# A change to a kernel

A Trainium2 kernel in raw Bass. Each change is traced through the code before it is run; then its result is given, and at the end why.

## The inputs

The reference program's inputs, by name, type and shape:

~~~text
L0_attn_x: float32 [8, 512, 128]
L0_attn_W_in: float32 [128, 1056]
L0_attn_A_log: float32 [32]
L0_attn_dt_bias: float32 [32]
L0_attn_B_norm_bias: float32 [1, 64]
L0_attn_C_norm_bias: float32 [1, 64]
L0_attn_W_out: float32 [256, 128]
L0_ffn_W_r: float32 [128, 128]
L0_ffn_W_k: float32 [128, 128]
L0_ffn_W_v: float32 [128, 128]
L0_ffn_mu_r: float32 [128]
L0_ffn_mu_k: float32 [128]
~~~

## The kernel

This version passes the check below. Parts that the changes do not touch are left out, as marked.

~~~python
from contextlib import ExitStack
import numpy as np
import concourse.bass as bass
from concourse import mybir
F32 = mybir.dt.float32
F32R = mybir.dt.float32r
I32 = mybir.dt.int32
ALU = mybir.AluOpType
ACT = mybir.ActivationFunctionType
AX_X = mybir.AxisListType.X
B, T, D = 8, 512, 128
L = 64
NC_ = T // L
NQ = B // 2
NT = NC_ * NQ
H, P, R, N = 32, 8, 2, 64
DI = H * P
G3 = R + 1
O_BC, O_Z, O_X, O_S = 0, G3 * N, G3 * N + DI, G3 * N + DI + DI * R
NS = 3 * H
WCOLS = O_S + NS
AK = 8
MAX_A = 68.0 / (0.5 * L / 2)
EPS_LN, EPS_RMS = 1e-5, 1e-6
SCALE2_INV = float(N * R)
MAGIC = 1.5 * 2.0 ** 23
TWO_PI_HI = 6.28125
TWO_PI_LO = float(2 * np.pi - 6.28125)
PI_IN = 3.1415925
MOM = 6
FLAG_AT = 6
# ... lines 32 to 47 stand in the diff
        "other": ~same,
        "late": ~same & (kl > mid),
        "early": ~same & (kl <= mid),
        "hot": (kl == m) & (m < L),
# ... lines 52 to 55 left out
def build(nc, x, w_in, a_log, dt_bias, bc_bias, w_out, w_r, w_k, w_v, mu, consts, out, force_general=False):
    ctx = ExitStack()
    with ctx:
        def sb(name, *shape, dt=F32):
            return ctx.enter_context(nc.sbuf_tensor(name, list(shape), dt))
        def sem(name):
            return ctx.enter_context(nc.semaphore(name))
# ... lines 63 to 66 left out
        def wait_past(eng, semaphore, value):
            if not isinstance(value, int) or value > 0:
                eng.wait_ge(semaphore, value)
        def steps(eng, n, body, first=1):
            for k in range(first):
                body(k)
            with eng.Fori(first, n) as k:
                body(k)
        x_all = sb("x_all", 128, NT, D)
        xnT_all = sb("xnT_all", 128, NT, 128)
        o_all = sb("o_all", 128, NT, D)
        w_sb = sb("w_sb", 128, WCOLS)
        cm = sb("cm", 128, len(CONSTS), 128)
# ... lines 80 to 85 left out
        dtb_sb = sb("dtb_sb", 128, H)
        negA = sb("negA", 128, H)
        bcb_sb = sb("bcb_sb", 128, G3 * N)
        flag = sb("flag", 128, 4)
        flag_i = sb("flag_i", 128, 1, dt=I32)
        th_all = sb("th_all", 128, NT, H)
# ... lines 92 to 98 stand in the diff
        f_all = sb("f_all", 128, NT, H)
        w2_all = sb("w2_all", 128, NT, 2, H)
        cs_all = sb("cs_all", 128, NT, 4 * H)
        ost_all = sb("ost_all", 128, NT, 6)
        ysq_all = sb("ysq_all", 128, NT, 1)
# ... lines 104 to 110 stand in the diff
        bank = [ps(n) for n in range(3)]
        scores = ctx.enter_context(nc.psum_tensor("scores", [128, R, 512], F32))
        bank += [scores[:, r, :] for r in range(R)] + [ps(n) for n in range(5, 8)]
        def c_(name):
            return cm[:, CONSTS.index(name), :]
        s_x = [sem(f"x_loaded{k}") for k in range(4)]
        s_w, s_wp = sem("w_scalars_loaded"), sem("w_in_loaded")
        s_w2 = sem("other_weights_loaded")
# ... lines 119 to 135 stand in the diff
        mdt = sb("mdt", 128, NT)
        def scratch(n):
            return o_all[:].rearrange("p t d -> p (t d)")[:, n * NT * H:(n + 1) * NT * H]\
                .rearrange("p (t h) -> p t h", h=H)
        pre3 = scratch(0)
        turns = scratch(1)
        ang = scratch(2)
# ... lines 143 to 148 stand in the diff
            return w2_all[:, bass.ds(n, 1)].rearrange("p t a h -> p (t a h)")
        def half(h):
            return slice(64 * h, 64 * h + 64)
        def carries(i):
            return not isinstance(i, int) or i < NT - NQ
        def flat(buf):
            return buf[:].rearrange("p t h -> p (t h)")
        x_hi = sb("x_hi", 128, 2, 128, dt=F32R)
        x_lo = sb("x_lo", 128, 2, 128, dt=F32R)
        w_hi = sb("w_hi", 128, O_S, dt=F32R)
        w_lo = sb("w_lo", 128, O_S, dt=F32R)
        s_split = sem("w_split")
# ... lines 161 to 163 left out
        zs = sb("zs", 128, NQ, DI)
        junk = sb("junk", 128, G3 * N)
        junk_y = sb("junk_y", 128, DI)
        msb = sb("msb", 128, 2, R)
        mse = sb("mse", 128, R)
# ... lines 169 to 175 left out
        sp = sb("sp", 128, DI)
        y = sb("y", 128, 2, DI)
        yt = sb("yt", 128, 2, 128)
        oh = sb("oh", 128, 128)
        xk = sb("xk", 128, DI * R)
# ... lines 181 to 187 stand in the diff
        G = {n: sem("g_" + n) for n in ("oh x1k fk_ps fk_sb s1 y_ps yk p_ps st zero own".split())}
        fst = sb("fst", 128, 2 * NQ, 6)
        fmo = sb("fmo", 128, 6, 2 * NQ)
# ... lines 191 to 207 left out
        C = {n: sem("c_" + n) for n in cnames}
        s_mix = sem("mixing_weights")
        stored = sem("stored")
        fac_v, fac_p = sem("factors_vector"), sem("factors_pool")
# ... lines 212 to 223 left out
        def moments(dve, stats, mo, n, chain, base, eps):
            n = n if isinstance(n, slice) else slice(0, n)
            even, odd = stats[:, n, 1], stats[:, n, 4]
            nc.vector.tensor_tensor(mo[:, 0, n], even, odd, ALU.add).then_inc(chain, 1)
            nc.vector.tensor_tensor(mo[:, 1, n], even, odd, ALU.subtract).then_inc(chain, 1)
            nc.vector.tensor_tensor(mo[:, 2, n], stats[:, n, 2], stats[:, n, 5], ALU.add).then_inc(chain, 1)
            dve.wait_ge(chain, base + 2)
            nc.vector.tensor_tensor(mo[:, 3, n], mo[:, 1, n], mo[:, 1, n], ALU.mult).then_inc(chain, 1)
            dve.wait_ge(chain, base + 4)
            nc.vector.scalar_tensor_tensor(out=mo[:, 4, n], in0=mo[:, 3, n], scalar=float(D // 4),
                                           in1=mo[:, 2, n], op0=ALU.mult, op1=ALU.add).then_inc(chain, 1)
            dve.wait_ge(chain, base + 5)
            nc.vector.tensor_scalar(mo[:, 5, n], mo[:, 4, n], 1.0 / D, float(eps), ALU.mult, ALU.add).then_inc(chain, 1)
        block = ctx.enter_context(nc.Block())
        @block.sync
        def _(sp_):
            for c in range(NC_):
# ... lines 241 to 255 stand in the diff
                    sp_.dma_start(
                        out.rearrange("(q h) (c l) d -> h c l q d", h=2, l=L)[h, bass.ds(c, 1)]
                        .rearrange("a l q d -> (a l) q d"),
                        o_all[64 * h:64 * h + 64, bass.ds(c * NQ, NQ)]).then_inc(stored, 16)
# ... lines 260 to 284 stand in the diff
                    pool.wait_ge(S["x_ps"], n - 1)
                    pool.wait_ge(S["zbc_ps"], n - 1)
                nc.gpsimd.tensor_tensor(x_lo[:, par], at(xnT_all, n), x_hi[:, par].bitcast(F32),
# ... lines 288 to 307 stand in the diff
                if not isinstance(n, int) or n >= 2:
                    pool.wait_ge(S["xg_ready"], n - 1)
                if isinstance(n, int) and n == 0:
                    pool.wait_ge(S["weights"], 2)
                nc.gpsimd.tensor_tensor(wx[:, par].rearrange("p a (h r) -> p (a h) r", r=R),
                                        w2_of(n).unsqueeze(2).broadcast_to([128, 2 * H, R]),
                                        rb[:, par].unsqueeze(1).broadcast_to([128, 2 * H, R]),
                                        ALU.mult).then_inc(S["w_ready"], 1)
# ... lines 316 to 328 left out
            def factors(c):
                cols = slice(c * 2 * NQ, (c + 1) * 2 * NQ)
                nc.gpsimd.tensor_tensor(tokc[:, 7, cols], tokc[:, 6, cols], halfn[:, 0:2 * NQ],
                                        ALU.pow).then_inc(fac_p, 1)
            def step(n, q, general):
                if within(n + 3) and not (isinstance(n, int) and n + 3 < 2):
                    lower_part(n + 3, (q + 3) % 2)
                if within(n + 2):
                    early(n + 2, q % 2)
                    decayed_z(n + 2, (q + 2) % NQ)
                if not general and within(n) and carries(n):
                    state(n, q)
                if isinstance(n, int) and 0 <= n - (NT - NQ) < NC_ // 2 - 1:
                    pool.wait_ge(fac_v, FAC_POW)
                    factors(n - (NT - NQ))
                if isinstance(n, int) and n == NT - 1:
                    pool.wait_ge(C["mom"], MOM)
                    rstd2(0)
            def rstd2(k):
                wait_past(pool, C["normed"], k * NQ)
                nc.gpsimd.tensor_tensor(frs[:, 0:NQ], fmo[:, 5, 0:NQ], halfn[:, 0:NQ], ALU.pow).then_inc(C["pow"], 1)
# ... lines 350 to 378 left out
            def chunk(k, par):
# ... lines 380 to 389 left out
                if isinstance(k, int) and k == 1:
                    pool.wait_ge(fac_v, 2 * FAC_POW)
# ... lines 392 to 394 left out
        def _(act):
            act.wait_ge(s_a, 32)
            nc.scalar.activation(negA[:], negA[:], ACT.Exp).then_inc(s2, 1)
            def copy_in(n, par):
                if not isinstance(n, int) or n >= 2:
# ... lines 400 to 436 stand in the diff
                nc.scalar.activation(dt, dt, ACT.Ln).then_inc(s2, 1)
            act.wait_ge(prep, FLAG_AT)
            nc.scalar.activation(halfpi[:, 1:2], halfpi[:, 0:1], ACT.Exp).then_inc(s_warm, 1)
            for j in range(2):
                act.wait_ge(p2, P_CUM[j])
                nc.scalar.activation(ec_all[:, 16 * j:16 * j + 16].rearrange("p t h -> p (t h)"), bank[4 + j][:],
                                     ACT.Exp, scale=flag[:, 0:1]).then_inc(s2, 1)
                nc.scalar.activation(eg_all[:, 16 * j:16 * j + 16].rearrange("p t h -> p (t h)"), bank[4 + j][:],
                                     ACT.Exp, scale=flag[:, 1:2]).then_inc(s2, 1)
# ... lines 446 to 453 left out
            def cos_sin(j, slots=range(4)):
                t = slice(16 * j, 16 * j + 16)
                act.wait_ge(v2, ANG_AT[j])
                for slot in slots:
                    src, scale, bias = ((turns, -1.0, halfpi[:, 0:1]), (ang_in, -1.0, 0.0), (ang_in, 1.0, 0.0),
                                        (turns, -1.0, halfpi[:, 0:1]))[slot]
                    nc.scalar.activation(cs_all[:, t, slot * H:slot * H + H], src[:, t], ACT.Sin, scale=scale,
                                         bias=bias).then_inc(s2, 1)
            cos_sin(0)
# ... lines 463 to 468 stand in the diff
                    cols = slice(2 * r * N, (2 * r + 1) * N)
                    nc.scalar.activation(junk[:, cols], bank[0][:, cols], ACT.Square,
# ... lines 471 to 484 stand in the diff
                                     ACT.Copy).then_inc(S["t_sb"], 1)
            def late_yt(i):
                act.wait_ge(S["yt_ps"], i + 1)
                act.wait_ge(S["o_ps"], i)
                nc.scalar.activation(yt[:].rearrange("p k m -> p (k m)"), bank[6][:, 0:DI], ACT.Copy).then_inc(S["yt_sb"], 1)
# ... lines 490 to 494 left out
            def late_o(i):
                act.wait_ge(S["o_ps"], i + 1)
                nc.scalar.activation(at(o_all, i), bank[6][:, DI:DI + D], ACT.Copy).then_inc(S["o_sb"], 1)
            def step(n, q):
# ... lines 499 to 505 stand in the diff
                if within(n - 1):
# ... lines 507 to 512 stand in the diff
            act.wait_ge(S["st_zero"], 2)
            for n in range(-2, NQ):
                step(n, n % NQ)
# ... lines 516 to 567 left out
                    nc.scalar.activation(ka[:], kr[:], ACT.Square).then_inc(C["k_act"], 1)
            chunks(act, chunk)
        @block.tensor
# ... lines 571 to 592 stand in the diff
                pe.wait_ge(S["x_lo"], n + 1)
                pe.wait_ge(S["z_silu"], n)
                for k, (a, b) in enumerate(parts):
                    mm = nc.tensor.matmul(bank[0][:, 0:O_X], a[:, par], b[:, 0:O_X], start=(k == 0), stop=(k == 2))
                mm.then_inc(S["zbc_ps"], 1)
            def project_x(n, par):
                pe.wait_ge(S["x_hi"], n + 1)
                pe.wait_ge(S["x_lo"], n + 1)
                pe.wait_ge(S["xg_ready"], n)
# ... lines 602 to 609 stand in the diff
            lf = la_all[:].rearrange("p t h -> p (t h)")
            E = NQ * H
            for j in range(2):
# ... lines 613 to 620 stand in the diff
                nc.tensor.matmul(bank[2 + j][:], c_("late"), lf[:, 512 * j:512 * j + 512], start=True, stop=False)
                nc.tensor.matmul(bank[2 + j][:, 0:w], c_("early"), lf[:, 512 * j + E:512 * j + E + w], start=False,
                                 stop=True).then_inc(p2, 1)
            def angle_sums(j):
                pe.wait_ge(v2, MT_AT)
                nc.tensor.matmul(bank[6 + j][:], c_("tri"), mt[:, 512 * j:512 * j + 512], start=True, stop=False)
                pe.wait_ge(v2, PRE_AT - NC_ // 2 * (1 - j))
                nc.tensor.matmul(bank[6 + j][:], c_("ones"), pre[:, 512 * j:512 * j + 512], start=False,
                                 stop=True).then_inc(p2, 1)
# ... lines 630 to 635 stand in the diff
                for k in range(2):
                    mm = nc.tensor.transpose(bank[2][:, 128 * k:128 * k + 128],
                                             turned_bc[:, q, k:k + 2].rearrange("p g n -> p (g n)"), c_("ident"))
                mm.then_inc(S["t_ps"], 1)
# ... lines 640 to 645 stand in the diff
                                              bt[half(r), par, 1 - r, half(h)], start=True, stop=True)
                mm.then_inc(S["sg_ps"], 1)
            def rx(buf, r):
                return buf.rearrange("p (h r e) -> p r h e", r=R, e=P)[:, r]
            def new_state(r, q, x):
                for h in range(2):
                    mm = nc.tensor.matmul(bank[5][half(1 - h), 0:DI], turned_bc[half(h), q, 2 * r], rx(x, r)[half(h)],
                                          start=(r == 0), stop=(r == R - 1))
                return mm
            def from_state(par, state, stop):
                for h in range(2):
                    mm = nc.tensor.matmul(bank[7][half(h), 0:DI], bt[half(1 - h), par, h, half(h)], state[half(1 - h)],
                                          start=True, stop=stop)
                return mm
            def within_chunk(a, r, x, start, stop):
                for h in range(2):
                    mm = nc.tensor.matmul(bank[7][half(h), 0:DI], sg[half(h), a, r], rx(x, r)[half(h)], start=start,
# ... lines 663 to 690 left out
                    nc.tensor.matmul(scores[:, 1, 0:1], c_("ident"), one[:], start=True, stop=True)
# ... lines 692 to 717 left out
            def y_turn(i, par):
                pe.wait_ge(S["y_ready"], i + 1)
                pe.wait_ge(S["o_sb"], i)
                for k in range(2):
                    mm = nc.tensor.transpose(bank[6][:, k * 128:k * 128 + 128], y[:, par, k * 128:k * 128 + 128],
                                             c_("ident"))
                mm.then_inc(S["yt_ps"], 1)
            def y_out(i):
                pe.wait_ge(S["yt_sb"], i + 1)
                for k in range(2):
                    mm = nc.tensor.matmul(bank[6][:, DI:DI + D], yt[:, k], wo_sb[:, k], start=(k == 0), stop=(k == 1))
                mm.then_inc(S["o_ps"], 1)
            def step(n, general):
                q, par, other = n % NQ, n % 2, (n + 1) % 2
                if 0 < n + 1 < NT:
                    project_x(n + 1, other)
                if n + 1 < NT:
                    turn(n + 1, (n + 1) % NQ)
                if n + 2 < NT:
                    project_bc(n + 2, par)
                if within(n) and not general:
                    inter(n, q, par)
                if within(n - 1):
                    y_turn(n - 1, other)
                if within(n):
                    (mix_general if general else mix)(n, q, par)
                if n + 1 < NT:
                    score(n + 1, other)
# ... lines 746 to 752 stand in the diff
            pe.wait_ge(prep, FLAG_AT)
            pe.wait_ge(s2, F_AT)
# ... lines 755 to 759 left out
            def chunk(k, par):
                if has(k):
                    wait_past(pe, C["shifted"], k)
                    for q in range(NQ):
                        pe.wait_ge(C["normed"], k * NQ + q + 1)
                        mm = nc.tensor.transpose(bank[0][:, q * 128:q * 128 + 128], xn2[:, q], c_("ident"))
                    mm.then_inc(C["tr_ps"], 1)
                if has(k, 1):
                    pe.wait_ge(C["k_act"], k)
                    wait_past(pe, C["f"], (k - 1) * NQ)
                    for q in range(NQ):
                        mm = nc.tensor.matmul(bank[3][:, q * D:q * D + D], ka[:, q * 128:q * 128 + 128], wv_half[:],
# ... lines 772 to 784 left out
                for q in range(NQ):
                    nc.tensor.matmul(bank[2][:, q * D:q * D + D], cur[:, q * 128:q * 128 + 128], w_cur[:, 1],
                                     start=True, stop=False)
                    mm = nc.tensor.matmul(bank[2][:, q * D:q * D + D], prev[:, q * 128:q * 128 + 128], w_prev[:, 1],
                                          start=False, stop=True)
                mm.then_inc(C["r_ps"], 1)
# ... lines 791 to 793 left out
        def _(dve):
            vec = nc.vector
            def first_stats(k):
# ... lines 797 to 825 stand in the diff
            vec.tensor_scalar(flag[:, 0:1], flag[:, 2:3], -1.0 if force_general else MAX_A, None, ALU.is_le)\
                .then_inc(prep, 1)
# ... lines 828 to 831 left out
            vec.memset(halfpi[:, 0:1], float(np.pi / 2)).then_inc(prep, 1)
            dve.wait_ge(s_w2, 16 * 6)
            vec.tensor_scalar(one_less_mu[:], mu_sb[:], -1.0, 1.0, ALU.mult, ALU.add).then_inc(s_mix, 1)
# ... lines 835 to 841 left out
            def link(ins, value=None):
                chain[0] += 1
                ins.then_inc(v2, 1)
                assert value in (None, chain[0]), (value, chain[0])
# ... lines 846 to 859 stand in the diff
                link(vec.tensor_scalar(dt, dt, 1e-4, 0.5, ALU.max, ALU.min), CLIP_AT - 1 + j)
            for j in range(2):
                dve.wait_ge(v2, CLIP_AT - 1 + j)
                link(vec.tensor_tensor(la_all[:, tiles_of(j)], dt_all[:, tiles_of(j)],
# ... lines 864 to 870 stand in the diff
            for c in range(1, NC_):
                dve.wait_ge(v2, chain[0])
                n = link(vec.tensor_tensor(pre3[:, NQ * c:NQ * c + NQ], pre3[:, NQ * c - NQ:NQ * c],
                                           th_all[:, NQ * c - NQ:NQ * c], ALU.add))
            assert n == PRE_AT, n
            def whole_turns(j):
                cols = cols_of(j)
                tf, af = flat(turns)[:, cols], flat(ang)[:, cols]
                dve.wait_ge(p2, P_ANG[j])
# ... lines 880 to 894 left out
            def cosine_angles(j):
                af = flat(ang)[:, cols_of(j)]
                vec.scalar_tensor_tensor(out=flat(turns)[:, cols_of(j)], in0=af, scalar=-1.0, in1=af, op0=ALU.mult,
                                         op1=ALU.max).then_inc(v2, 1)
# ... lines 899 to 902 left out
            cosine_angles(0)
            chain[0] = ANG_AT[0]
# ... lines 905 to 912 stand in the diff
                vec.tensor_tensor(bc[:], bank[0][:, 0:G3 * N], bcb_sb[:], ALU.mult).then_inc(S["bc_ready"], 1)
            def rotations(n, q):
                dve.wait_ge(S["bc_ready"], n + 1)
                vec.tensor_tensor(rot[:], bc[:].rearrange("p (g a n) -> p g a n", g=G3, a=2).unsqueeze(3)
                                  .broadcast_to([128, G3, 2, 2, H]),
                                  at(cs_all, n).rearrange("p (a j n) -> p a j n", a=2, j=2).unsqueeze(1)
                                  .broadcast_to([128, G3, 2, 2, H]), ALU.mult).then_inc(S["rotated"], 1)
                dve.wait_ge(S["rotated"], n + 1)
# ... lines 921 to 950 left out
            def tokens_general(i, q, par):
# ... lines 952 to 954 left out
                def token(t):
                    n = i * L + t
                    hot = cm[:, CONSTS.index("hot"), bass.ds(t, 1) if not isinstance(t, int) else slice(t, t + 1)]
                    wait_past(dve, G["fk_ps"], n)
                    vec.tensor_scalar(oh[:], c_("other"), hot, None, ALU.mult).then_inc(G["oh"], 1)
# ... lines 960 to 975 left out
                    vec.tensor_tensor(st[:, q], bank[5][:, 0:DI], sk[:], ALU.add).then_inc(G["st"], 1)
                steps(dve, L, token, first=1 if isinstance(i, int) and i == 0 else 0)
                dve.wait_ge(G["yk"], (i + 1) * L)
            def stats(i):
                vec.bn_stats(at(ost_all, i), at(o_all, i)).then_inc(S["ost_done"], 1)
            def factor_terms(t, base):
                moments(dve, ost_all, tokc, t, fac_v, base, 0.0)
# ... lines 983 to 992 stand in the diff
                    i = k * NQ + q
                    mm = vec.scalar_tensor_tensor(out=x_all[:, i], in0=o_all[:, i], scalar=tokc[:, 7, i:i + 1],
                                                  in1=x_all[:, i], op0=ALU.mult, op1=ALU.add)
                mm.then_inc(C["x1_first"], 1)
            def stats2(k):
                for q in range(NQ):
                    vec.bn_stats(fst[:, q], at(x_all, k * NQ + q)).then_inc(C["stats"], 1)
# ... lines 1000 to 1012 left out
            def step(n, q, general):
                if within(n - 1):
                    if general:
                        tokens_general(n - 1, (q - 1) % NQ, (q + 1) % 2)
                    elif carries(n - 1):
                        state(n - 1, (q - 1) % NQ)
                    gated(n - 1, (q - 1) % NQ, (q + 1) % 2, general)
                if within(n):
                    mask(n)
                if within(n - 3):
                    dve.wait_ge(S["o_sb"], n - 2)
                    stats(n - 3)
                if isinstance(n, int) and n == NT - NQ:
                    dve.wait_ge(S["ost_done"], NT - 2 * NQ)
                    dve.wait_ge(S["ysq_done"], NT - 2 * NQ)
                    factor_terms(slice(0, NT - 2 * NQ), 0)
                if isinstance(n, int) and n == NT - 3:
                    residual(0)
                if isinstance(n, int) and n == NT - 2:
                    dve.wait_ge(C["x1_first"], 1)
                    stats2(0)
                if isinstance(n, int) and n == NT - 1:
                    dve.wait_ge(C["stats"], NQ)
                    moments(dve, fst, fmo, NQ, C["mom"], 0, EPS_LN)
                if isinstance(n, int) and n == NT:
                    norm_bias(0)
                    residual(1)
                    dve.wait_ge(C["x1_first"], 2)
                    stats2(1)
                if within(n + 1):
                    weighted_x(n + 1, (q + 1) % 2, 0)
                if within(n + 2) and not (isinstance(n, int) and n == -2):
                    biased(n + 2)
                if within(n + 1):
                    weighted_x(n + 1, (q + 1) % 2, 1)
                if within(n + 2):
                    rotations(n + 2, (q + 2) % NQ)
# ... lines 1050 to 1146 left out
~~~

## The check

Each version is built for the chip and then run in the instruction-level simulator with its race detector on. The run must end, and the outputs must be finite and agree with the reference within bounds. A version can fail by a data race, a semaphore race, a deadlock, NaN or inf, wrong values, a read of memory that it has not written, or a refusal by the build. The simulator fills memory that was never written with NaN and refuses most reads of bytes that still belong to an earlier tile. The race detector takes semaphore waits and drains, with what follows from them, as order. Queue order serves between TensorE's matmuls and transposes, except in the row-tile case below; on another engine it does not order a compute instruction's write after an earlier compute instruction's read, whatever the distance. It also counts as data races, when nothing orders them, two engines on one PSUM bank and 32-partition quadrant, reads included; two matmuls from different row tiles of one tiling mode into one bank and quadrant; and two Pool instructions in which different Q7 cores both read or both write the same 16 partitions, the cores being counted from each operand's start partition. A wait on an engine's compute instruction covers its earlier compute instructions. Most reads of SBUF or PSUM bytes last written under another tensor's name are refused, padding included.

## Change 1, to the kernel above

~~~diff
--- before.py
+++ after.py
@@ -32,16 +32,21 @@
 S_A, S_LN, S_CUM, F_AT, TABLES_AT = 1, 3, 7, 10, 19
 MIN_AT, SIG_AT, CLIP_AT, LA_AT, DTSUM_AT, MT_AT, PRE_AT = 2, 3, 5, 7, 8, 9, 17
 ANG_AT = (23, 29)
-G_AT, B_AT, WSUM_AT = 2, 5, 6
+G_AT, B_AT = 2, 4
+P_NEXT = (7, 8)
+FIRST_MOM = 5
 P_CUM, P_DECAY, P_ANG = (1, 2), (3, 5), (4, 6)
 FAC_POW = MOM + 3
-CONSTS = ["ident", "masks", "tri", "ones", "centre", "other", "late", "early", "hot"]
+CONSTS = ["ident", "centring", "shift", "edge", "masks", "tri", "ones", "centre", "other", "late", "early", "hot"]
 def constants():
     k, m = np.arange(128)[:, None], np.arange(128)[None, :]
     same, kl, ml = k // L == m // L, k % L, m % L
     mid = L // 2 - 1
     mats = {
         "ident": k == m,
+        "centring": (k == m) - 1.0 / D,
+        "shift": same & (kl == ml + 1),
+        "edge": same & (kl == 0) & (ml == L - 1),
         "masks": np.where(m < L, kl < ml, kl == ml),
         "tri": same & (kl <= ml),
         "ones": same,
@@ -92,7 +97,7 @@
         dt_all = sb("dt_all", 128, NT, H)
         g_all = sb("g_all", 128, NT, H)
         b_all = sb("b_all", 128, NT, H)
-        bnext = sb("bnext", 128, NT, H)
+        s_all = sb("s_all", 128, NT, NS)
         la_all = sb("la_all", 128, NT, H)
         ec_all = sb("ec_all", 128, NT, H)
         eg_all = sb("eg_all", 128, NT, H)
@@ -104,7 +109,10 @@
         csq_all = sb("csq_all", 128, NT, 1)
         tokc = sb("tokc", 128, 8, NT)
         halfn = sb("halfn", 128, 8)
-        epst = sb("epst", 128, 4)
+        rs_all = sb("rs_all", 128, NT)
+        eps_all = sb("eps_all", 128, NT)
+        w_s = sb("w_s", 128, NS)
+        rsn = sb("rsn", 128, 2)
         one = sb("one", 128, 1)
         def ps(n):
             return ctx.enter_context(nc.psum_tensor(f"bank{n}", [128, 512], F32))
@@ -119,17 +127,15 @@
         s_a = sem("decay_inputs_loaded")
         s_c, s_c2 = sem("identity_loaded"), sem("consts_loaded")
         s_ones = sem("fills_done")
-        s_bn = sem("next_b_shifted")
         prep = sem("prep_vector")
         bn8 = sb("bn8", 128, 2, AK, 6)
-        mo8 = sb("mo8", 128, 2, 6, AK)
-        mean8 = sb("mean8", 128, 2, AK)
-        rs8 = sb("rs8", 128, 2, AK)
-        xn8 = sb("xn8", 128, AK, D)
-        xt8 = sb("xt8", 128, AK, 128)
-        a_st, a_mo, a_me, a_rs, a_xn, a_tr, a_ev, a_mm, a_sm, a_kept, a_dt, a_exp = (sem(n) for n in (
-            "a_stats", "a_moments", "a_means", "a_rstd", "a_normed", "a_transposed", "a_evacuated", "a_projected",
-            "a_lam_theta", "a_kept", "a_dt", "a_exp"))
+        mo8 = sb("mo8", 128, 2, 5, AK)
+        a_st, a_mo, a_rs, a_tr, a_ev, a_mm, a_scaled, a_tanh, a_dt, a_exp = (sem(n) for n in (
+            "a_stats", "a_moments", "a_rstd", "a_transposed", "a_evacuated", "a_projected", "a_scaled", "a_tanh",
+            "a_dt", "a_exp"))
+        s_eps = sem("eps_scaled")
+        s_ws, s_wc, s_whi = sem("w_scalars_centred"), sem("w_in_centred"), sem("w_high")
+        TURN_BANKS = (0, 1, 4, 5)
         v2, s2, p2, g2 = (sem("tables_" + n) for n in ("vector", "scalar", "tensor", "pool"))
         s_warm = sem("exp_table_loaded")
         halfpi = sb("halfpi", 128, 2)
@@ -143,6 +149,8 @@
         ang_in = scratch(3)
         def within(n):
             return not isinstance(n, int) or 0 <= n < NT
+        def of_tile(buf, n):
+            return buf[:, n:n + 1] if isinstance(n, int) else buf[:, bass.ds(n, 1)]
         def w2_of(n):
             if isinstance(n, int):
                 return w2_all[:, n].rearrange("p a h -> p (a h)")
@@ -181,7 +189,7 @@
         fk = sb("fk", 128, H)
         sk = sb("sk", 128, DI)
         yk = sb("yk", 128, DI)
-        names = ("x_hi x_lo zbc_ps x_ps bc_ready rotated bc_turned x_silu z_silu sq_done mse_ready rb_ready w_ready "
+        names = ("x_hi x_lo zbc_ps x_ps bc_ready rotated bc_turned rs_now x_silu z_silu sq_done mse_ready rb_ready w_ready "
                  "zec_ready x1_ready xg_ready t_ps t_sb sg_ps sg_ready p_ps p_added st_ready inter_ps y_ps y_ready ysq_done "
                  "yt_ps yt_sb o_ps o_sb ost_done st_zero weights").split()
         S = {n: sem(n) for n in names}
@@ -241,15 +249,11 @@
                 for h in range(2):
                     sp_.dma_start(x_all[64 * h:64 * h + 64, NQ * c:NQ * c + NQ, :],
                                   x.rearrange("(q h) (c l) d -> h c l q d", h=2, l=L)[h, c]).then_inc(s_x[c // 2], 16)
-            sp_.dma_start(cm[:, 1:], consts[:, 128:].rearrange("p (n m) -> p n m", m=128)).then_inc(s_c2, 16)
             sp_.dma_start(w_sb[:, 0:O_S], w_in[:, 0:O_S]).then_inc(s_wp, 16)
+            sp_.dma_start(cm[:, 2:], consts[:, 256:].rearrange("p (n m) -> p n m", m=128)).then_inc(s_c2, 16)
             for dst, src in ((wo_sb[:], w_out.rearrange("(k p) n -> p k n", p=128)), (wr_sb[:], w_r), (wk_sb[:], w_k),
                              (wv_sb[:], w_v), (mu_sb[:], mu), (bcb_sb[:], bc_bias.partition_broadcast(128))):
                 sp_.dma_start(dst, src).then_inc(s_w2, 16)
-            sp_.wait_ge(g2, B_AT)
-            for h in range(2):
-                sp_.dma_start(bnext[64 * h:64 * h + L - 1], b_all[64 * h + 1:64 * h + L]).then_inc(s_bn, 16)
-                sp_.dma_start(bnext[64 * h + L - 1:64 * h + L, 0:NT - NQ], b_all[64 * h:64 * h + 1, NQ:]).then_inc(s_bn, 16)
             with sp_.Fori(0, NC_) as c:
                 sp_.wait_ge(C["outv"], (c + 1) * NQ)
                 for h in range(2):
@@ -260,25 +264,19 @@
             sp_.wait_ge(stored, 2 * 16 * NC_)
         @block.gpsimd
         def _(pool):
-            pool.dma_start(cm[:, 0], consts[:, 0:128]).then_inc(s_c, 16)
+            pool.dma_start(cm[:, 0:2], consts[:, 0:256].rearrange("p (n m) -> p n m", m=128)).then_inc(s_c, 16)
             pool.dma_start(w_sb[:, O_S:], w_in[:, O_S:]).then_inc(s_w, 16)
             pool.dma_start(negA[:], a_log.partition_broadcast(128)).then_inc(s_a, 16)
             pool.dma_start(dtb_sb[:], dt_bias.partition_broadcast(128)).then_inc(s_a, 16)
             nc.gpsimd.memset(halfn[:], -0.5).then_inc(s_ones, 1)
-            nc.gpsimd.memset(epst[:], EPS_RMS).then_inc(s_ones, 1)
             nc.gpsimd.memset(one[:], 1.0).then_inc(s_ones, 1)
             nc.gpsimd.memset(st[:], 0.0).then_inc(S["st_zero"], 1)
             nc.gpsimd.memset(curT[:, 1], 0.0).then_inc(S["st_zero"], 1)
-            pool.wait_ge(s_ones, 3)
+            pool.wait_ge(s_ones, 2)
             for k in range(NT // AK):
-                pool.wait_ge(a_mo, (k + 1) * MOM)
-                if k >= 2:
-                    pool.wait_ge(a_xn, (k - 1) * AK)
-                nc.gpsimd.tensor_tensor(rs8[:, k % 2], mo8[:, k % 2, 5, :], halfn[:, 0:AK], ALU.pow).then_inc(a_rs, 1)
-            pool.wait_ge(s_wp, 16)
-            nc.gpsimd.tensor_copy(w_hi[:], w_sb[:, 0:O_S]).then_inc(s_split, 1)
-            pool.wait_ge(s_split, 1)
-            nc.gpsimd.tensor_tensor(w_lo[:], w_sb[:, 0:O_S], w_hi[:].bitcast(F32), ALU.subtract).then_inc(s_split, 1)
+                pool.wait_ge(a_mo, (k + 1) * FIRST_MOM)
+                nc.gpsimd.tensor_tensor(rs_all[:, k * AK:k * AK + AK], eps_all[:, k * AK:k * AK + AK], halfn[:, 0:AK],
+                                        ALU.pow).then_inc(a_rs, 1)
             def lower_part(n, par):
                 pool.wait_ge(S["x_hi"], n + 1)
                 if not isinstance(n, int) or n >= 2:
@@ -288,20 +286,20 @@
                                         ALU.subtract).then_inc(S["x_lo"], 1)
             lower_part(0, 0)
             lower_part(1, 1)
+            pool.wait_ge(v2, PRE_AT)
             for j in range(2):
                 t = slice(16 * j, 16 * j + 16)
-                pool.wait_ge(v2, CLIP_AT - 1 + j)
                 nc.gpsimd.tensor_tensor(g_all[:, t], b_all[:, t], dt_all[:, t], ALU.mult).then_inc(g2, 1)
-            nc.gpsimd.memset(bnext[:, NT - NQ:], 0.0).then_inc(g2, 1)
             for j in range(2):
                 t = slice(16 * j, 16 * j + 16)
                 pool.wait_ge(g2, 1 + j)
                 nc.gpsimd.tensor_tensor(b_all[:, t], dt_all[:, t], g_all[:, t], ALU.subtract).then_inc(g2, 1)
-            pool.wait_ge(s_bn, 4 * 16)
-            nc.gpsimd.tensor_tensor(bnext[:], bnext[:], g_all[:], ALU.add).then_inc(g2, 1)
             def early(n, par):
                 pool.wait_ge(S["sq_done"], n + 1)
-                nc.gpsimd.tensor_tensor(mse[:], msb[:, par], epst[:, 0:R], ALU.add).then_inc(S["mse_ready"], 1)
+                if isinstance(n, int) and n == 0:
+                    pool.wait_ge(s_eps, 1)
+                nc.gpsimd.tensor_tensor(mse[:], msb[:, par], of_tile(eps_all, n).broadcast_to([128, R]), ALU.add)\
+                    .then_inc(S["mse_ready"], 1)
                 pool.wait_ge(S["mse_ready"], n + 1)
                 nc.gpsimd.tensor_tensor(rb[:, par], mse[:], halfn[:, 0:R], ALU.pow).then_inc(S["rb_ready"], 1)
                 pool.wait_ge(S["rb_ready"], n + 1)
@@ -400,37 +398,35 @@
                     act.wait_ge(S["x_ps"], n - 1)
                     act.wait_ge(S["zbc_ps"], n - 1)
                     act.wait_ge(S["x_lo"], n - 1)
+                if isinstance(n, int) and n < 2:
+                    act.wait_ge(a_ev, 1)
                 nc.scalar.activation(x_hi[:, par], at(xnT_all, n), ACT.Copy).then_inc(S["x_hi"], 1)
-            def lam_theta(k, j):
-                act.wait_ge(a_mm, k * 2 + j + 1)
-                ps = bank[2 + j][:, 0:4 * NS].rearrange("p (t s) -> p t s", t=4)
-                t = bass.ds(k * AK + 4 * j, 4)
-                nc.scalar.activation(b_all[:, t], ps[:, :, H:2 * H], ACT.Tanh, scale=0.5).then_inc(a_sm, 1)
-                nc.scalar.activation(th_all[:, t], ps[:, :, 2 * H:], ACT.Copy).then_inc(a_sm, 1)
+            def evacuate(n):
+                act.wait_ge(a_tr, n + 1)
+                nc.scalar.activation(xnT_all[:, 4 * n:4 * n + 4], bank[TURN_BANKS[n % 4]][:], ACT.Copy).then_inc(a_ev, 1)
+            def tanh_lam(k):
+                act.wait_ge(a_scaled, 2 * (k + 1))
+                t = slice(k * AK, k * AK + AK)
+                nc.scalar.activation(b_all[:, t], s_all[:, t, H:2 * H], ACT.Tanh, scale=0.5).then_inc(a_tanh, 1)
             def exp_dt(k):
-                act.wait_ge(a_dt, (k + 1) * 2)
-                dt = dt_all[:, bass.ds(k * AK, AK)]
+                act.wait_ge(a_dt, k + 1)
+                dt = dt_all[:, k * AK:k * AK + AK]
                 nc.scalar.activation(dt, dt, ACT.Exp).then_inc(a_exp, 1)
-            def first_phase(k):
-                for j in range(2):
-                    act.wait_ge(a_tr, k * 2 + j + 1)
-                    wait_past(act, a_mm, k * 2 + j - 1)
-                    wait_past(act, a_kept, k * 2 + j - 1)
-                    nc.scalar.activation(xt8[:, 4 * j:4 * j + 4], bank[j][:], ACT.Copy).then_inc(a_ev, 1)
-                def keep(j):
-                    act.wait_ge(a_ev, k * 2 + j + 1)
-                    nc.scalar.activation(xnT_all[:, bass.ds(k * AK + 4 * j, 4)], xt8[:, 4 * j:4 * j + 4],
-                                         ACT.Copy).then_inc(a_kept, 1)
-                keep(0)
-                keep(1)
-                if not (isinstance(k, int) and k == 0):
-                    exp_dt(k - 1)
-                lam_theta(k, 0)
-                lam_theta(k, 1)
-            steps(act, NT // AK, first_phase)
+            act.wait_ge(s_ws, 1)
+            nc.scalar.activation(w_s[:], bank[6][:, 0:NS], ACT.Copy).then_inc(s_ws, 1)
+            for n in range(2 * NT // AK):
+                evacuate(n)
+                if n in (4, 6):
+                    tanh_lam(n // 2 - 2)
+                    exp_dt(n // 2 - 2)
+            for j in range(2):
+                act.wait_ge(s_wc, j + 1)
+                nc.scalar.activation(w_hi[:, 480 * j:480 * j + 480], bank[6 + j][:, 0:480], ACT.Copy).then_inc(s_whi, 1)
             copy_in(0, 0)
             copy_in(1, 1)
-            exp_dt(NT // AK - 1)
+            for k in (2, 3):
+                tanh_lam(k)
+                exp_dt(k)
             for j in range(2):
                 act.wait_ge(v2, MIN_AT - 1 + j)
                 dt = dt_all[:, 16 * j:16 * j + 16]
@@ -463,6 +459,7 @@
             def squares(n, par):
                 act.wait_ge(S["bc_ready"], n + 1)
                 if not isinstance(n, int) or n >= 2:
+                    act.wait_ge(S["x_silu"], n - 1)
                     act.wait_ge(S["rb_ready"], n - 1)
                 act.wait_ge(S["sq_done"], n)
                 for r in range(R):
@@ -471,14 +468,18 @@
                                          scale=float(N) ** -0.5, accum_out=msb[:, par, r:r + 1])
                 nc.scalar.activation(junk[:, N:2 * N], bank[0][:, N:2 * N], ACT.Square, scale=float(N) ** -0.5,
                                      accum_out=at(csq_all, n)).then_inc(S["sq_done"], 1)
-            def x_gate(n):
+            def rstd_of(n, par):
+                nc.scalar.activation(rsn[:, par:par + 1], of_tile(rs_all, n), ACT.Copy).then_inc(S["rs_now"], 1)
+            def x_gate(n, par):
+                act.wait_ge(S["rs_now"], n + 1)
                 act.wait_ge(S["x_ps"], n + 1)
-                nc.scalar.activation(bank[1][:], bank[1][:], ACT.Silu).then_inc(S["x_silu"], 1)
+                nc.scalar.activation(bank[1][:], bank[1][:], ACT.Silu, scale=rsn[:, par:par + 1]).then_inc(S["x_silu"], 1)
             def z_gate(n, q):
-                act.wait_ge(S["zbc_ps"], n + 1)
+                act.wait_ge(S["rs_now"], n + 1)
                 if not isinstance(n, int) or n >= NQ:
                     act.wait_ge(S["y_ready"], n - NQ + 1)
-                nc.scalar.activation(zs[:, q], bank[0][:, O_Z:O_Z + DI], ACT.Silu).then_inc(S["z_silu"], 1)
+                nc.scalar.activation(zs[:, q], bank[0][:, O_Z:O_Z + DI], ACT.Silu, scale=rsn[:, q % 2:q % 2 + 1])\
+                    .then_inc(S["z_silu"], 1)
             def turned(n, par):
                 act.wait_ge(S["t_ps"], n + 1)
                 nc.scalar.activation(bt[:, par].rearrange("p g m -> p (g m)"), bank[2][:, 0:2 * 128],
@@ -499,7 +500,7 @@
                 if within(n - 2):
                     late_o(n - 2)
                 if within(n + 1):
-                    x_gate(n + 1)
+                    x_gate(n + 1, (q + 1) % 2)
                     turned(n + 1, (q + 1) % 2)
                 if within(n + 3) and not (isinstance(n, int) and n + 3 < 2):
                     copy_in(n + 3, (q + 3) % 2)
@@ -507,6 +508,7 @@
                     late_yt(n - 1)
                 if within(n + 2):
                     squares(n + 2, q % 2)
+                    rstd_of(n + 2, q % 2)
                     z_gate(n + 2, (q + 2) % NQ)
                 if within(n - 1):
                     late_ysq(n - 1, (q + 1) % 2)
@@ -571,22 +573,34 @@
         def _(pe):
             pe.wait_ge(s_c, 16)
             pe.wait_ge(s_w, 16)
-            def first_phase(k):
-                for j in range(2):
-                    wait_past(pe, a_ev, k * 2 + j - 1)
-                    for t in range(4 * j, 4 * j + 4):
-                        pe.wait_ge(a_xn, k * AK + t + 1)
-                        mm = nc.tensor.transpose(bank[j][:, (t % 4) * 128:(t % 4) * 128 + 128], xn8[:, t], c_("ident"))
-                    mm.then_inc(a_tr, 1)
-                for j in range(2):
-                    pe.wait_ge(a_ev, k * 2 + j + 1)
-                    wait_past(pe, a_sm, (k * 2 + j - 1) * 2)
-                    wait_past(pe, a_dt, k * 2 + j - 1)
-                    for t in range(4 * j, 4 * j + 4):
-                        mm = nc.tensor.matmul(bank[2 + j][:, (t % 4) * NS:(t % 4) * NS + NS], xt8[:, t], w_sb[:, O_S:],
-                                              start=True, stop=True)
-                    mm.then_inc(a_mm, 1)
-            steps(pe, NT // AK, first_phase)
+            nc.tensor.matmul(bank[6][:, 0:NS], c_("centring"), w_sb[:, O_S:], start=True, stop=True).then_inc(s_ws, 1)
+            def turn_x(n):
+                pe.wait_ge(s_x[n // 2], 64)
+                wait_past(pe, a_ev, n - 3)
+                for t in range(4 * n, 4 * n + 4):
+                    mm = nc.tensor.transpose(bank[TURN_BANKS[n % 4]][:, (t % 4) * 128:(t % 4) * 128 + 128], x_all[:, t],
+                                             c_("ident"))
+                mm.then_inc(a_tr, 1)
+            def project_scalars(n):
+                pe.wait_ge(a_ev, n + 1)
+                wait_past(pe, a_scaled, n - 1)
+                for t in range(4 * n, 4 * n + 4):
+                    mm = nc.tensor.matmul(bank[2 + n % 2][:, (t % 4) * NS:(t % 4) * NS + NS], xnT_all[:, t], w_s[:],
+                                          start=True, stop=True)
+                mm.then_inc(a_mm, 1)
+            def centre_w(j):
+                pe.wait_ge(s_wp, 16)
+                nc.tensor.matmul(bank[6 + j][:, 0:480], c_("centring"), w_sb[:, 480 * j:480 * j + 480], start=True,
+                                 stop=True).then_inc(s_wc, 1)
+            turn_x(0)
+            turn_x(1)
+            pe.wait_ge(s_ws, 2)
+            for n in range(2 * NT // AK):
+                if n + 2 < 2 * NT // AK:
+                    turn_x(n + 2)
+                project_scalars(n)
+            for j in range(2):
+                centre_w(j)
             parts = ((x_hi, w_hi), (x_hi, w_lo), (x_lo, w_hi))
             def project_bc(n, par):
                 pe.wait_ge(S["x_hi"], n + 1)
@@ -602,8 +616,8 @@
                 for k, (a, b) in enumerate(parts):
                     mm = nc.tensor.matmul(bank[1][:], a[:, par], b[:, O_X:O_S], start=(k == 0), stop=(k == 2))
                 mm.then_inc(S["x_ps"], 1)
+            pe.wait_ge(s_whi, 2)
             pe.wait_ge(s_split, 2)
-            pe.wait_ge(a_ev, 2 * NT // AK)
             project_x(0, 0)
             project_bc(0, 0)
             pe.wait_ge(s_c2, 16)
@@ -613,8 +627,7 @@
                 pe.wait_ge(v2, LA_AT - 1 + j)
                 nc.tensor.matmul(bank[4 + j][:], c_("centre"), lf[:, 512 * j:512 * j + 512], start=True,
                                  stop=True).then_inc(p2, 1)
-            pe.wait_ge(a_sm, 4 * NT // AK)
-            pe.wait_ge(a_dt, 2 * NT // AK)
+            pe.wait_ge(a_scaled, 2 * NT // AK)
             mt, pre = flat(th_all), flat(pre3)
             def decay_to_next(j):
                 w = 512 if j == 0 else 512 - E
@@ -630,6 +643,16 @@
             for j in range(2):
                 decay_to_next(j)
                 angle_sums(j)
+            bf, gf = flat(b_all), flat(g_all)
+            for j in range(2):
+                w = 512 if j == 0 else 512 - E
+                pe.wait_ge(g2, B_AT)
+                pe.wait_ge(s2, S_CUM)
+                nc.tensor.matmul(bank[4 + j][:], c_("shift"), bf[:, 512 * j:512 * j + 512], start=True, stop=False)
+                nc.tensor.matmul(bank[4 + j][:, 0:w], c_("edge"), bf[:, 512 * j + E:512 * j + E + w], start=False,
+                                 stop=False)
+                nc.tensor.matmul(bank[4 + j][:], c_("ident"), gf[:, 512 * j:512 * j + 512], start=False,
+                                 stop=True).then_inc(p2, 1)
             def turn(n, q):
                 pe.wait_ge(S["bc_turned"], n + 1)
                 pe.wait_ge(S["t_sb"], n)
@@ -640,6 +663,8 @@
             def score(n, par):
                 pe.wait_ge(S["t_sb"], n + 1)
                 pe.wait_ge(S["sg_ready"], n)
+                if n == 0:
+                    pe.wait_ge(S["weights"], 2)
                 for r in range(R):
                     for h in range(2):
                         mm = nc.tensor.matmul(scores[half(h), r, 0:L], bt[half(r), par, r, half(h)],
@@ -746,7 +771,9 @@
                 if within(n - 1):
                     y_out(n - 1)
             def tiles(general):
-                for n in range(-1, NT + 1):
+                step(-1, general)
+                pe.wait_ge(S["weights"], 4)
+                for n in range(NT + 1):
                     step(n, general)
             pe.wait_ge(s_w2, 16 * 6)
             pe.wait_ge(s_split, 2)
@@ -797,29 +824,41 @@
                 dve.wait_ge(s_x[k], 64)
                 for t in range(AK):
                     vec.bn_stats(bn8[:, k % 2, t], x_all[:, k * AK + t]).then_inc(a_st, 1)
+                st8, mo, base = bn8[:, k % 2], mo8[:, k % 2], k * FIRST_MOM
                 dve.wait_ge(a_st, (k + 1) * AK)
-                moments(dve, bn8[:, k % 2], mo8[:, k % 2], AK, a_mo, k * MOM, EPS_LN)
-                vec.tensor_scalar(mean8[:, k % 2], mo8[:, k % 2, 0, :], 0.5, None, ALU.mult).then_inc(a_me, 1)
-            def biased_dt(k):
-                for j in range(2):
-                    t = slice(k * AK + 4 * j, k * AK + 4 * j + 4)
-                    dve.wait_ge(a_sm, 2 * (k * 2 + j + 1))
-                    vec.tensor_tensor(dt_all[:, t], bank[2 + j][:, 0:4 * NS].rearrange("p (t s) -> p t s", t=4)[:, :, 0:H],
-                                      dtb_sb[:].unsqueeze(1).broadcast_to([128, 4, H]), ALU.add).then_inc(a_dt, 1)
+                vec.tensor_tensor(mo[:, 0], st8[:, :, 1], st8[:, :, 4], ALU.subtract).then_inc(a_mo, 1)
+                vec.tensor_tensor(mo[:, 1], st8[:, :, 2], st8[:, :, 5], ALU.add).then_inc(a_mo, 1)
+                dve.wait_ge(a_mo, base + 1)
+                vec.tensor_tensor(mo[:, 2], mo[:, 0], mo[:, 0], ALU.mult).then_inc(a_mo, 1)
+                dve.wait_ge(a_mo, base + 3)
+                vec.scalar_tensor_tensor(out=mo[:, 3], in0=mo[:, 2], scalar=float(D // 4), in1=mo[:, 1], op0=ALU.mult,
+                                         op1=ALU.add).then_inc(a_mo, 1)
+                dve.wait_ge(a_mo, base + 4)
+                vec.tensor_scalar(eps_all[:, k * AK:k * AK + AK], mo[:, 3], 1.0 / D, float(EPS_LN), ALU.mult, ALU.add)\
+                    .then_inc(a_mo, 1)
+            def scaled(k):
+                dve.wait_ge(a_rs, k + 1)
+                for n in (2 * k, 2 * k + 1):
+                    t = slice(4 * n, 4 * n + 4)
+                    dve.wait_ge(a_mm, n + 1)
+                    vec.tensor_tensor(s_all[:, t], bank[2 + n % 2][:, 0:4 * NS].rearrange("p (t s) -> p t s", t=4),
+                                      rs_all[:, t].unsqueeze(2).broadcast_to([128, 4, NS]), ALU.mult).then_inc(a_scaled, 1)
+                t = slice(k * AK, k * AK + AK)
+                dve.wait_ge(a_scaled, 2 * k + 2)
+                vec.tensor_tensor(dt_all[:, t], s_all[:, t, 0:H], dtb_sb[:].unsqueeze(1).broadcast_to([128, AK, H]),
+                                  ALU.add).then_inc(a_dt, 1)
             first_stats(0)
             dve.wait_ge(s_a, 32)
             for k in range(NT // AK):
                 if k + 1 < NT // AK:
                     first_stats(k + 1)
-                dve.wait_ge(a_me, k + 1)
-                dve.wait_ge(a_rs, k + 1)
-                if k >= 1:
-                    dve.wait_ge(a_tr, k * 2)
-                for t in range(AK):
-                    vec.tensor_scalar(xn8[:, t], x_all[:, k * AK + t], mean8[:, k % 2, t:t + 1], rs8[:, k % 2, t:t + 1],
-                                      ALU.subtract, ALU.mult).then_inc(a_xn, 1)
-                if k >= 1:
-                    biased_dt(k - 1)
+                if k == NT // AK - 1:
+                    for j in range(2):
+                        dve.wait_ge(s_whi, j + 1)
+                        cols = slice(480 * j, 480 * j + 480)
+                        vec.tensor_tensor(w_lo[:, cols], bank[6 + j][:, 0:480], w_hi[:, cols].bitcast(F32), ALU.subtract)\
+                            .then_inc(s_split, 1)
+                scaled(k)
             dve.wait_ge(s2, S_A)
             vec.tensor_reduce(flag[:, 2:3], negA[:], AX_X, ALU.max).then_inc(prep, 1)
             dve.wait_ge(prep, 1)
@@ -846,14 +885,14 @@
                 return chain[0]
             tiles_of = lambda j: slice(16 * j, 16 * j + 16)
             for j in range(2):
-                if j == 1:
-                    biased_dt(NT // AK - 1)
                 dve.wait_ge(a_exp, 2 * j + 2)
                 dt = dt_all[:, tiles_of(j)]
                 link(vec.tensor_scalar(dt, dt, 1e9, 1.0, ALU.min, ALU.add), MIN_AT - 1 + j)
-            dve.wait_ge(a_sm, 4 * NT // AK)
+            dve.wait_ge(a_tanh, NT // AK)
             link(vec.tensor_scalar(b_all[:], b_all[:], 0.5, 0.5, ALU.mult, ALU.add), SIG_AT)
             dve.wait_ge(v2, SIG_AT)
+            dve.wait_ge(a_rs, NT // AK)
+            vec.tensor_scalar(eps_all[:], eps_all[:], EPS_RMS, None, ALU.mult).then_inc(s_eps, 1)
             for j in range(2):
                 dve.wait_ge(s2, S_LN - 1 + j)
                 dt = dt_all[:, tiles_of(j)]
@@ -864,7 +903,7 @@
                                        negA[:].unsqueeze(1).broadcast_to([128, 16, H]), ALU.mult), LA_AT - 1 + j)
             link(vec.tensor_reduce(mdt[:], dt_all[:], AX_X, ALU.add))
             dve.wait_ge(v2, LA_AT + 1)
-            link(vec.scalar_tensor_tensor(out=th_all[:], in0=th_all[:], scalar=1.0 / H,
+            link(vec.scalar_tensor_tensor(out=th_all[:], in0=s_all[:, :, 2 * H:], scalar=1.0 / H,
                                           in1=mdt[:].unsqueeze(2).broadcast_to([128, NT, H]), op0=ALU.mult,
                                           op1=ALU.mult), MT_AT)
             link(vec.memset(pre3[:, 0:NQ], 0.0))
@@ -905,8 +944,9 @@
             def token_weights(j):
                 t = tiles_of(j)
                 dve.wait_ge(s2, S_CUM)
-                dve.wait_ge(g2, WSUM_AT)
-                vec.tensor_tensor(w2_all[:, t, 0], bnext[:, t], eg_all[:, t], ALU.mult).then_inc(S["weights"], 1)
+                dve.wait_ge(p2, P_NEXT[j])
+                vec.tensor_tensor(w2_all[:, t, 0], bank[4 + j][:].rearrange("p (t h) -> p t h", h=H), eg_all[:, t],
+                                  ALU.mult).then_inc(S["weights"], 1)
                 vec.tensor_tensor(w2_all[:, t, 1], g_all[:, t], eg_all[:, t], ALU.mult).then_inc(S["weights"], 1)
             def biased(n):
                 dve.wait_ge(S["zbc_ps"], n + 1)
@@ -983,10 +1023,10 @@
                 dve.wait_ge(fac_v, base + MOM)
                 vec.scalar_tensor_tensor(out=tokc[:, 1, t], in0=ysq_all[:, t, 0], scalar=EPS_LN, in1=tokc[:, 5, t],
                                          op0=ALU.mult, op1=ALU.add).then_inc(fac_v, 1)
-                vec.tensor_scalar(tokc[:, 2, t], csq_all[:, t, 0], EPS_RMS, EPS_LN * EPS_RMS * SCALE2_INV, ALU.add,
-                                  ALU.mult).then_inc(fac_v, 1)
+                vec.tensor_tensor(tokc[:, 2, t], csq_all[:, t, 0], eps_all[:, t], ALU.add).then_inc(fac_v, 1)
                 dve.wait_ge(fac_v, base + MOM + 2)
-                vec.tensor_tensor(tokc[:, 6, t], tokc[:, 1, t], tokc[:, 2, t], ALU.add).then_inc(fac_v, 1)
+                vec.scalar_tensor_tensor(out=tokc[:, 6, t], in0=tokc[:, 2, t], scalar=EPS_LN * EPS_RMS * SCALE2_INV,
+                                         in1=tokc[:, 1, t], op0=ALU.mult, op1=ALU.add).then_inc(fac_v, 1)
             def residual(k):
                 dve.wait_ge(fac_p, k // 2 + 1)
                 for q in range(NQ):
~~~

### Trace

1. The diff in order.
- Constants: B_AT 5→4, P_NEXT=(7,8), FIRST_MOM=5; matrices centring, shift and edge join `cm`.
- Buffers: out go bnext, epst, mean8, rs8, xn8, xt8. In come s_all, rs_all, eps_all, w_s, rsn; mo8 shrinks to 5 rows.
- Semaphores: s_ws, s_wc, s_whi, s_eps, a_scaled, a_tanh, rs_now. Turn banks are 0, 1, 4, 5.
- SP: the bnext DMAs go; cm is loaded as 0:2 (Pool queue) and 2: (SP).
- Pool: rs_all by pow, no weight split, b/g after PRE_AT, `early` adds eps_all.
- ACT: evacuates straight to xnT_all, writes w_s and w_hi, `rstd_of`, scaled gates, a new wait in `squares`.
- PE: transposes raw x_all, projects with w_s, centres the weights, sums next-b in banks 4 and 5, waits on weights.
- DVE: shorter moments, `scaled`, w_lo, eps_all times EPS_RMS, token_weights from PSUM, factor terms.

2. Constants. `centring`=I−1/D is symmetric, so `centring.T @ w` removes each column's mean and raw x times it equals centred x times w. Indices are 0 ident, 1 centring, 2 shift. PE waits `s_c` 16 for 0:2, and `s_c2` 16 precedes every use of shift and edge. Both loads are single DMAs on their own semaphores.

3. Space. Added: s_all 32·96·4=12288, cm 1536, w_s 384, rs_all and eps_all 256, rsn 8. Removed: bnext, xn8 and xt8 12288, plus about 200. Growth is near 2 KiB, and the total cannot be formed because allocations are left out.

4. First moments. Per k, increments are 1 difference, 2 sum, 3 square, 4 fused, 5 eps_all. The waits base+1, +3, +4 cover mo[0]; mo[1] and mo[2]; mo[3]. Pool waits (k+1)·5. At k=2 bn8[0] and mo8[0] are rewritten after k=1's own a_mo waits, which cover k=0's readers.

5. Could the first phase deadlock? PE: turn 0, turn 1, then for n turn(n+2), project(n).
- turn(4) reuses bank 0 and waits a_ev 1; turn(7) waits a_ev 4.
- project(2) waits a_scaled 1; project(7) waits a_ev 8 and a_scaled 6, the latter given by scaled(2).
- ACT at n=4 runs tanh_lam(0), needing a_scaled 2, thus a_mm 2; project(0) and project(1) need only a_ev 2. At n=6 it needs a_scaled 4, thus project(3), which needs a_ev 4.
- DVE at k=3 waits s_whi before scaled(3). centre_w follows project(7), which needs scaled(2), already issued. ACT has by then only evacuate(7) left ahead of w_hi.
No cycle appears.

6. Banks in that phase. Banks 2 and 3: project(n) waits n−1, so n−2 has been read. Bank 6: w_s is copied out before `s_ws` 2, and centre_w(0) follows. DVE reads bank 6 after `s_whi` 1, while ACT reads bank 7. `angle_sums` comes after `s_split` 2, so both banks are free. decay_to_next waits a_scaled 8. Banks 0, 1, 4 and 5 are covered by a_ev 8. The PSUM collision rule of the Trainium skill's PSUM page is thus respected.

7. Is s_ws met by different increments? Wait 1 can only be met by PE's increment, since ACT's follows that wait. It closes.

8. Split operands: w_hi columns 0:480 and 480:960 cover O_S=960. The PSUM read by ACT is legal, and w_lo takes one PSUM and one SBUF input on DVE, which the Trainium skill's PSUM page allows. PE waits s_whi 2 and s_split 2. copy_in(0) and (1) wait a_ev 1 (tiles 0–3); later ones wait x_ps, behind PE's a_ev 8.

9. eps_all in place: the write waits a_rs 4, so Pool's pow reads are over. Pool's `early(0)` waits s_eps 1 and later tiles follow it. factor_terms reads it on DVE after ysq_done 24, which lies behind rb and hence s_eps. The factor keeps its count: MOM+1, +2, +3=FAC_POW.

10. Values: B and C stay unscaled by rstd. rsqrt(raw²+EPS_RMS·(var+EPS_LN)) is exactly the RMS factor after rstd. x and z take rstd through `scale`. csq and its eps scale with the same square as ysq and o's variance, so the output ratio is unchanged. s_all feeds dt, tanh and theta, all after rs_all.

11. rsn: does rstd_of(n+2) overwrite a slot still being read? At tile 2 (step 0), `squares` waits x_silu 1, which is x_gate(0), issued in step −1; z_gate(0) was issued in step −2, so the wait covers it. Mid-run, tile 17 waits x_silu 16, i.e. x_gate(15). Tile 31 waits 30, x_gate(29). Parities agree: tile n uses n%2 in all three calls. RAW is held by rs_now n+1. rs_all comes to ACT through bc_ready, after DVE's a_rs 4. z_gate lost its zbc_ps wait; `squares` just before waited bc_ready n+1, and `biased` waited zbc_ps n+1.

12. Next-b. g2 is 1, 2 for g and 3, 4 for b; PE waits 4. p2 counts: centre 1, 2; decay and angle 3, 4, 5, 6; next 7, 8. S_CUM 7 means all four ec/eg reads of banks 4 and 5 ended. For j=0 edge takes columns 128:640 (w=512); for j=1 640:1024 (w=384). Row l=63 receives row 0 of tile +4, and the last chunk gets g alone. The first matmul of each group covers the whole bank with start, and the rest add.

13. Are banks 4 and 5 overwritten before token_weights reads them? bank[4] is scores[1]: score(0) waits weights 2, which includes j=0's read. Bank 5 is first written in step 0, after weights 4, which includes j=1's read. Could weights 4 hang? step(−1) does turn(0), project_bc(1), score(0) first, so DVE's steps −2 and −1 are served. The calls of token_weights are in left-out lines; the printed lines show no cycle.

14. Removed waits: bnext's s_bn, a_kept and a_sm go with their buffers. Pool's b and g now wait v2 17, above CLIP and SIG. The a_exp, a_tanh and prep waits have matching producers. th_all is now fully written from s_all before its read.

15. Forecast: nothing found fails. The riskiest new access is rsn's two-slot reuse, closed by `act.wait_ge(S["x_silu"], n - 1)`; next is bank 5's read, closed by weights 4. Residual doubt lies in left-out lines, space and rounding.

Verdict before the run: it passes the check (chance of passing: 80 in 100).

### Result

The version passed the check. It also gave the right result on a Trainium2 chip.

## Why change 1 passed

A near version failed with a semaphore race:

~~~text
SemaphoreRace: DVE (I-5784) waits for semaphore $130 w_split >= 2, which can be met by DVE (I-5782) (incremented it to 2) and also by Activation (I-887) (incremented it to 3): on hardware the wait may pass after either.
~~~

From that version to this one (the hunks that bear on the fault; 8 others are left out):

~~~diff
--- before.py
+++ after.py
@@ -134,5 +135,5 @@
             "a_dt", "a_exp"))
         s_eps = sem("eps_scaled")
-        s_ws, s_wc = sem("w_scalars_centred"), sem("w_in_centred")
+        s_ws, s_wc, s_whi = sem("w_scalars_centred"), sem("w_in_centred"), sem("w_high")
         TURN_BANKS = (0, 1, 4, 5)
         v2, s2, p2, g2 = (sem("tables_" + n) for n in ("vector", "scalar", "tensor", "pool"))
@@ -421,5 +422,5 @@
             for j in range(2):
                 act.wait_ge(s_wc, j + 1)
-                nc.scalar.activation(w_hi[:, 480 * j:480 * j + 480], bank[6 + j][:, 0:480], ACT.Copy).then_inc(s_split, 1)
+                nc.scalar.activation(w_hi[:, 480 * j:480 * j + 480], bank[6 + j][:, 0:480], ACT.Copy).then_inc(s_whi, 1)
             copy_in(0, 0)
             copy_in(1, 1)
@@ -611,5 +617,6 @@
                     mm = nc.tensor.matmul(bank[1][:], a[:, par], b[:, O_X:O_S], start=(k == 0), stop=(k == 2))
                 mm.then_inc(S["x_ps"], 1)
-            pe.wait_ge(s_split, 4)
+            pe.wait_ge(s_whi, 2)
+            pe.wait_ge(s_split, 2)
             project_x(0, 0)
             project_bc(0, 0)
@@ -846,5 +855,5 @@
                 if k == NT // AK - 1:
                     for j in range(2):
-                        dve.wait_ge(s_split, j + 1)
+                        dve.wait_ge(s_whi, j + 1)
                         cols = slice(480 * j, 480 * j + 480)
                         vec.tensor_tensor(w_lo[:, cols], bank[6 + j][:, 0:480], w_hi[:, cols].bitcast(F32), ALU.subtract)\
~~~

The easiest place to break is the counting of the weight split. ACT writes `w_hi` in two halves and DVE subtracts each half into `w_lo`. In this version ACT's copies increment `s_whi` and DVE waits `dve.wait_ge(s_whi, j + 1)`. ACT is the only printed engine incrementing it, so 2 can mean only that the second copy is done.

The near version used `s_split` for both: ACT's copy ended `.then_inc(s_split, 1)`, and DVE, which increments `s_split` itself, waited `dve.wait_ge(s_split, j + 1)`. The message says `w_split >= 2` can be met by DVE I-5782 (to 2) or Activation I-887 (to 3). Likely I-5782 is the first `w_lo` subtract and I-887 the second `w_hi` copy. DVE's own increment could then release its read of `w_hi[:, 480:960]` and `bank[7]` before ACT had finished. That is a real ordering hole; its effect on a chip is not run.

The rule, that no wait may be met by one increment and also, in its place, by a different unordered one, comes from the message. PE's single `pe.wait_ge(s_split, 4)` became `s_whi` 2 and `s_split` 2. In the earlier kernel Pool alone incremented `s_split`.

The trace in hindsight. Step 8 lists PE's waits on the split, "PE waits s_whi 2 and s_split 2", and step 6 has DVE's `s_whi` 1. Neither gives the wait that decided, DVE's second one (`s_whi` 2 here), nor asks who increments the semaphores; step 7 tests that only for `s_ws`. Step 15 ranks `rsn` first, whereas the near run failed on the split semaphore.

Step 5 is false twice. "need only a_ev 2": `pe.wait_ge(s_ws, 2)` also stands before them, as do `turn_x(2)` and `turn_x(3)`. "only evacuate(7) left ahead of w_hi": `project_scalars(7)` waits `a_ev` 8, so by `centre_w` nothing is left.

Step 12's "the last chunk gets g alone" holds only for its row l=63: the `shift` matmul covers all columns, so the other rows still receive the next row's b. Step 14's "go with their buffers" does not fit `a_sm`: it guarded banks 2 and 3, `b_all` and `th_all`, which stay, and `a_scaled` and `a_tanh` take over its work.

Step 13 rested on left-out calls of `token_weights`, step 3 on an unformed space total. The pass settles both doubts for the build and simulator.

To carry over. When a change moves a split or hand-off from one engine to two, list every engine that increments each semaphore waited on, and check that the waiting engine's own increment cannot reach the value in place of the other's.
